# A change to a kernel

A Trainium2 kernel in raw Bass. Each change is traced through the code before it is run; then its result is given, and at the end why.

## The inputs

From the reference program:

~~~python
kernel_name = 'mk_xattn_ffn_d2_seqx_r4_0a30f8'
~~~

The reference program's inputs, by name, type and shape:

~~~text
x: float32 [16, 112, 256]
ctx_1024: float32 [16, 375, 256]
mask_BxS_bk1: bool [16, 112]
L0_xattn_Wq: float32 [256, 1024]
L0_xattn_Wk: float32 [256, 1024]
L0_xattn_Wv: float32 [256, 1024]
L0_xattn_Wo: float32 [1024, 256]
L0_xattn_bo: float32 [256]
L0_ffn_gate_w: float32 [2, 256]
L0_ffn_w1: float32 [2, 256, 1024]
L0_ffn_b1: float32 [2, 1024]
L0_ffn_w2: float32 [2, 1024, 256]
L0_ffn_b2: float32 [2, 256]
L0_ffn_sw1: float32 [256, 1024]
L0_ffn_sb1: float32 [1024]
L0_ffn_sw2: float32 [1024, 256]
L0_ffn_sb2: float32 [256]
L1_ffn_weight_int8: int8 [256, 256]
L1_ffn_weight_scale: float32 [256, 1]
L1_ffn_bias: float32 [256]
~~~

## The kernel

This version passes the check below. Parts that the changes do not touch are left out, as marked.

~~~python
from contextlib import ExitStack
import concourse.bass as bass
from concourse import mybir
F32 = mybir.dt.float32
F32R = mybir.dt.float32r
BF16 = mybir.dt.bfloat16
I8 = mybir.dt.int8
U8 = mybir.dt.uint8
I32 = mybir.dt.int32
ALU = mybir.AluOpType
ACT = mybir.ActivationFunctionType
AX = mybir.AxisListType
P = 128
LN_EPS = 1e-5
QUANT_EPS = 1e-5
NEG_BIG = 1e9
QMAX = 127.0
# ... lines 18 to 23 stand in the diff
def positive(value):
    return value > 0 if isinstance(value, int) else True
def build_program(nc, x, ctx_t, ctx_n, row_mask, wq, wk, wv, wo, bo, gate, ffn_up, ffn_b1, ffn_down, ffn_b2,
                  w_int8, w_scale, q_bias, out):
    S, B, D = x.shape
# ... lines 29 to 41 left out
    XSCALE = D ** -0.5
    assert JT * CJ == C and CJ <= P and S <= P and INNER == 2 * 512 and H * S <= 4 * 512
    GB = 4
    NG = B // GB
# ... lines 46 to 48 left out
    SLOTS = NG + 1
    ROWS = SLOTS * GT
    SHARED_W, FIRST_W, SECOND_W = 0, 1, 2
    SEGMENTS = [("shared", 0), ("shared", 1), ("slot", 0), ("slot", SLOTS - 1)] + \
               [("slot", i) for i in range(1, SLOTS - 1)] + [("shared", 2), ("shared", 3)]
    assert NG == 4
    NS = len(SEGMENTS)
    SLOT_ORDER = [i for kind, i in SEGMENTS if kind == "slot"]
    FIRST_SLOT = [kind for kind, _ in SEGMENTS].index("slot")
    CHOSEN = SLOTS - 2
    def segment_weights(s):
        kind, _ = SEGMENTS[s]
        return SHARED_W if kind == "shared" else (FIRST_W, SECOND_W)[(s - FIRST_SLOT) % 2]
    def is_slot(s):
        return 0 <= s < NS and SEGMENTS[s][0] == "slot"
    with ExitStack() as ctx:
        def sb(name, shape, dt=F32, stack=ctx):
            return stack.enter_context(nc.sbuf_tensor(name, shape, dt))
        def sem(name):
            return ctx.enter_context(nc.semaphore(name))
        bank = [ctx.enter_context(nc.psum_tensor(f"bank{i}", [P, 512], F32)) for i in range(8)]
        bank_b = [bank[6 + i][:, :].bitcast(BF16) for i in range(2)]
        heads_bank = [bank[6], bank[7]]
        x_all = sb("x_all", [S, B, D])
        ident = sb("ident", [P, P])
        ident_b = sb("ident_b", [P, P], BF16)
# ... lines 75 to 90 stand in the diff
        gate_in = sb("gate_in", [P, KT, 2])
        gate_diff = sb("gate_diff", [P, KT])
        gate_row = sb("gate_row", [S, D])
        gate_work = sb("gate_work", [P, D])
# ... lines 95 to 105 left out
        place = sb("place", [S, B], I32)
        place_now = sb("place_now", [S, 1], I32)
        mask_words = sb("mask_words", [S, B // 4], I32)
# ... lines 109 to 113 left out
        xn = [sb(f"xn{i}", [S, D])[:, :] for i in range(2)]
        extreme = sb("extreme", [S, 2, B])
# ... lines 116 to 152 left out
                heads_t = sb("heads_t", [P, PAIRS, S], F32, shared)
            heads_hi = sb("heads_hi", [P, PAIRS, S], F32R, attn)
        with ExitStack() as ffn:
            xs_hi, xs_lo = ([sb(f"xs_{n}{e}", [P, KT, GT], F32R, ffn) for e in range(2)] for n in ("hi", "lo"))
            ffn_weights(FIRST_W, ffn)
            ffn_weights(SECOND_W, ffn)
            hid = [sb(f"hid{i}", [P, GT], F32, ffn) for i in range(2)]
            hid_hi, hid_lo = ([sb(f"hid_{n}{i}", [P, GT], F32R, ffn) for i in range(3)] for n in ("hi", "lo"))
            y_t = sb("y_t", [P, KT, GT], F32, ffn)
            xn_more = sb("xn_more", [S, 2 * D], F32, ffn)
            xn += [xn_more[:, i * D:(i + 1) * D] for i in range(2)]
            rows_in = [sb(f"rows_in{i}", [S, GB, D], F32, ffn) for i in range(2)]
            y_rows = [sb(f"y_rows{i}", [S, 2 * D], F32, ffn) for i in range(2)]
            idle_hid = sb("idle_hid", [P, 2, MT], F32, ffn)
            idle_pair = sb("idle_pair", [P, 2, MT, 2], F32R, ffn)
            idle_row = sb("idle_row", [2, 2 * D], F32, ffn)
            b2_both = sb("b2_both", [P, KT], F32, ffn)
            b2_expert = sb("b2_expert", [P, 2, KT], F32, ffn)
            second = sb("second", [P, CHOSEN], F32, ffn)
            first = sb("first", [P, CHOSEN], F32, ffn)
            which = sb("which", [P, CHOSEN], I32, ffn)
            b1_slot = sb("b1_slot", [P, CHOSEN, MT], F32, ffn)
# ... lines 175 to 181 stand in the diff
        out_t = [sb(f"out_t{i}", [P, KT, GT]) for i in range(NG)]
        ratio = [sb(f"ratio{i}", [S, GB * D]) for i in range(2)]
        xi = [sb(f"xi{i}", [S, GB, D], BF16) for i in range(3)]
        xi_t = [sb(f"xi_t{i}", [P, KT, GT], BF16) for i in range(2)]
# ... lines 186 to 221 left out
        xn_ready = [sem(f"xn_ready{i}") for i in range(3)]
# ... lines 223 to 263 left out
        rows_hi = sem("rows_hi")
        y_rows_ready = sem("y_rows_ready")
        stored = [sem(f"stored{i}") for i in range(2)]
# ... lines 267 to 272 stand in the diff
        up_ready = sem("up_ready")
        relu_ready = sem("relu_ready")
        hid_rounded = sem("hid_rounded")
# ... lines 276 to 294 left out
        extreme_step = sem("extreme_step")
# ... lines 296 to 313 left out
        def turn_y_stage(s):
            if s + 1 == FIRST_SLOT or s == NS - 1:
                return 4
            return 3 if s == NS - 2 else 6
# ... lines 318 to 331 left out
        def y_banks(s):
            if s == NS - 1:
# ... lines 334 to 339 left out
        class Units:
            def __init__(self, pair, r):
                if isinstance(pair, int) and pair == 0 and r < 4:
                    self.queries, self.before, self.rounded = 1, (4 * r, 4 * r), 5 * r
                else:
                    self.queries = 2 if r % 4 < 2 else 0
                    self.before = (7 * pair + 2 + (0, 4, 8, 11, 14)[r], 9 * pair - 2 + (0, 5, 10, 14, 18)[r])
                    self.rounded = 10 * pair + (0, 6, 12, 16, 20)[r]
# ... lines 348 to 359 left out
            def first(self, which):
                return next(k for step in self.steps() for k in step if k % 2 == which)
# ... lines 362 to 384 left out
        for c in range(2):
            for src, hi, lo in ((wk, wk_hi, wk_lo), (wv, wv_hi, wv_lo)):
                half = slice(512 * c, 512 * c + 512)
                PIECES.append((src[:, :, half], hi[:, :, half], lo[:, :, half],
# ... lines 389 to 432 left out
        def _(eng):
# ... lines 434 to 438 left out
            def load_wq(c):
                half = slice(512 * c, 512 * c + 512)
                eng.dma_start(wq_sb[:, :, half], wq[:, :, half]).then_inc(wq_loaded[c], 16)
            eng.dma_start(x_all[:, 0:GB, :], x[:, 0:GB, :]).then_inc(x_loaded[0], 16)
# ... lines 443 to 452 left out
            eng.dma_start(x_all[:, GB:B, :], x[:, GB:B, :]).then_inc(x_loaded[1], 16)
# ... lines 454 to 465 left out
            eng.dma_start(routed.rearrange("(a s) d -> s a d", s=S),
                          xn[1].rearrange("s (a d) -> s a d", a=1).broadcast_to([S, ROWS // S, D])) \
# ... lines 468 to 542 left out
            for i in range(NG):
# ... lines 544 to 548 left out
            eng.wait_ge(out_stored, 16 * 2 * NG)
        @block.gpsimd
        def _(eng):
# ... lines 552 to 554 left out
            eng.affine_select(out=ident[:, :], in_=ident[:, :], compare_op=ALU.not_equal, fill=1.0, base=0,
# ... lines 556 to 558 left out
            eng.affine_select(out=ident_b[:, :], in_=ident_b[:, :], compare_op=ALU.not_equal, fill=1.0, base=0,
                              pattern=[[-1, P]], channel_multiplier=1).then_inc(ident_b_ready, 1)
            eng.memset(xn[1], 0.0).then_inc(blank_ready, 1)
# ... lines 562 to 566 left out
            eng.iota(place[:, :], pattern=[[S, B]], base=0, channel_multiplier=1).then_inc(pool_step, 1)
            eng.wait_ge(pool_step, 5)
            eng.affine_select(out=upto[:, :], in_=upto[:, :], compare_op=ALU.is_ge, fill=0.0, base=0,
# ... lines 570 to 572 left out
            eng.tensor_scalar(from_end[:, :], token[:, :], -1.0, float(ROWS), ALU.mult, ALU.add).then_inc(lists_ready, 1)
            def add_bo(b):
                eng.wait_ge(xn_ready[0], b + 1)
                eng.tensor_tensor(x_all[:, b, :], x_all[:, b, :], bo_row[:, :], ALU.add).then_inc(bo_added, 1)
            def batch(b, last=False):
                for c, u in ((0, 2 * b), (1, 2 * b + 1)):
                    for s in range(HH):
# ... lines 580 to 586 left out
                        eng.tensor_tensor(probs[s][:, :], probs[s][:, :], row_rcp[:, s:s + 1].broadcast_to([S, C]),
                                          ALU.mult).then_inc(probs_ready, 1)
                        if scattering:
                            scatter(b - 2, xn[1])
# ... lines 591 to 602 left out
            scatter(B - 2, xn[1])
            scatter(B - 1, xn[0])
# ... lines 605 to 609 left out
                    eng.indirect_dma_start(y_back[g % 2][:, j, :], None, answers,
                                           bass.IndirectOffsetOnAxis(place[:, b:b + 1], 0)) \
                       .then_inc(gathered[g % 2], 16)
            for h in range(2):
# ... lines 614 to 619 stand in the diff
            eng.wait_ge(scale_step, 4)
            eng.tensor_scalar(out_scale[:, :], ws_col[:, :], x_scale[:, 0:1], None, ALU.mult) \
               .then_inc(out_scale_ready, 1)
        @block.scalar
        def _(eng):
            def piece_hi(i, h=None):
# ... lines 626 to 629 left out
                else:
                    eng.wait_ge(*piece_loaded(i))
                    for k in range(2) if h is None else (h,):
# ... lines 633 to 641 left out
            def unit(f, k, cf, odd):
                eng.wait_ge(proj_ready[k % 2], f.count(k))
                if k <= Q_UNIT:
                    ps, dest = queries(f, k, odd)
                    eng.activation(dest(q_parts[cf], 0), ps, ACT.Copy, scale=SCALE).then_inc(hi_ready, 1)
# ... lines 647 to 664 left out
            def exponential(visit, v, i):
                r = QUAD * v + i
                eng.wait_ge(max_ready, QUAD * visit + i + 1)
                eng.activation(probs[r][:, :], SCORE_BANKS[i][0:S, 0:C], ACT.Exp,
                               bias=neg_max[:, r:r + 1], accum_out=row_sum[:, r:r + 1]).then_inc(exp_ready, 1)
            def batch(pair, odd, first=False, last=False):
                b = pair + odd
                for c, u, project, _, units, later_units in halves(pair, odd, last):
                    steps = later_units.steps()
                    for v in range(2):
# ... lines 675 to 697 left out
                        elif v == 1 and t is not None:
# ... lines 699 to 703 left out
                        half = half_of(b, c, v, 0)
                        if half and half[0] == "up":
                            piece_hi(FFN_PIECE, half[1])
                        elif half:
                            raw, hi, _, rounded, _ = attention_weights(half[0])
                            if half[0] == "wo":
                                eng.wait_ge(weights_split, FFN_PIECE)
                                eng.wait_ge(wo_loaded, 16)
                            eng.activation(piece_half(hi, half[1]), piece_half(raw, half[1]), ACT.Copy) \
# ... lines 713 to 735 left out
            def group_out(g):
                for i in range(2):
                    eng.wait_ge(xn_turned[2], 2 * g + i + 1)
                    for j in range(2):
                        o = eng.activation(xn_t[:, :, GB * g + 2 * i + j, :],
# ... lines 741 to 753 stand in the diff
                k = s - FIRST_SLOT
                return b1_col[:, 1 + k, m:m + 1] if k < 2 else b1_slot[:, k - 2, m:m + 1]
            def output_bias(s, k):
# ... lines 757 to 760 left out
            def y_out(s):
# ... lines 762 to 766 left out
                for k in range(KT):
                    eng.activation(y_t[:, k, :], down_banks(s)[k][:, 0:GT], ACT.Identity, bias=output_bias(s, k)) \
# ... lines 769 to 781 left out
            def relu(s, m):
# ... lines 783 to 788 left out
                bias = hidden_bias(s, m)
                o = eng.activation(hid[n % 2][:, :], bank[n % 3][:, 0:GT], ACT.Relu, bias=bias)
                if not is_slot(s):
                    o = eng.activation(hid_hi[n % 3][:, :], bank[n % 3][:, 0:GT], ACT.Relu, bias=bias)
                o.then_inc(relu_ready, 1)
            eng.wait_ge(mask_ready, 1)
            for s in range(NS):
                for m in range(MT):
# ... lines 797 to 805 left out
                    if s >= 1 and m == Y_OUT:
                        y_out(s - 1)
                    if m == turn_y_stage(s) + 1 and is_slot(s - 1):
# ... lines 809 to 816 stand in the diff
                eng.wait_ge(energy_ready, t + 1)
                if t >= 2:
                    eng.wait_ge(p2_turned, t - 1)
                eng.activation(energy[t % 2], energy_bank(t)[0:S, 0:C], ACT.Identity,
                               scale=XSCALE, bias=mask_bias[:, t:t + 1]).then_inc(masked_ready, 1)
            def soft(t):
                j = t % HH
                eng.wait_ge(neg_ready, t + 1)
                eng.activation(attn_p[t % 2], energy[t % 2], ACT.Exp, bias=neg_max[:, j:j + 1],
                               accum_out=row_sum[:, j:j + 1]).then_inc(p2_ready, 1)
            def attn_out(t):
                eng.wait_ge(p2_turned, t + 1)
                eng.activation(attn_t[t % 2][:, :, :], turned_bank(t)[0:CJ, 0:JT * S]
# ... lines 830 to 844 stand in the diff
                    eng.wait_ge(clip_ready, i - 1)
                for j in range(VECTOR_RATIOS[i], GB):
                    b = GB * i + j
                    o = eng.activation(ratio[i % 2][:, j * D:(j + 1) * D], x_all[:, b, :], ACT.Identity,
                                       scale=ratio_scale[:, b:b + 1], bias=ratio_shift[:, b:b + 1])
# ... lines 850 to 856 left out
            def answers_out(i):
                for part in (slice(0, GT),) if i < NG - 1 else (slice(0, 2 * S), slice(2 * S, GT)):
                    for k in range(KT):
                        eng.wait_ge(acc_ready, KT * i + k + 1)
                        eng.activation(out_t[i][:, k, part], bank[2 * (i % 2) + k][:, part], ACT.Identity,
                                       scale=out_scale[:, k:k + 1], bias=qb_col[:, k:k + 1]).then_inc(out_t_ready, 1)
# ... lines 863 to 873 left out
            xi_out(NG - 1)
            answers_out(NG - 2)
            answers_out(NG - 1)
        @block.vector
        def _(eng):
            def piece_lo(i, h=None):
# ... lines 880 to 883 left out
                else:
                    for k in range(2) if h is None else (h,):
# ... lines 886 to 896 left out
            def norm_stats(norm, j, b):
                eng.bn_stats(norm.stats[:, j, :], x_all[:, b, :]).then_inc(norm.step, 1)
            def norm_moments(norm, j):
                eng.bn_aggr(norm.moments[:, j, :], norm.stats[:, j, :]).then_inc(norm.step, 1)
            def norm_op(norm, base, i, cols):
                var, half, term, bits, rstd = (t[:, cols] for t in (norm.var, norm.half, norm.term, norm.bits,
                                                                    norm.rstd))
                if i != 1:
                    eng.wait_ge(norm.step, base + i)
                if i == 0:
                    o = eng.tensor_scalar(var, norm.moments[:, cols, 1], LN_EPS, None, ALU.add)
                elif i == 1:
                    o = eng.tensor_scalar(half, norm.moments[:, cols, 1], LN_EPS, -0.5, ALU.add, ALU.mult)
                elif i == 2:
                    o = eng.tensor_scalar(bits, var.bitcast(I32), 1, None, ALU.arith_shift_right)
                elif i == 3:
                    o = eng.tensor_scalar(bits, bits, -1.0, RSQRT_MAGIC, ALU.mult, ALU.add)
                elif cols == slice(0, 1):
                    if i % 3 == 1:
                        o = eng.tensor_scalar(term, rstd, rstd, None, ALU.mult)
                    elif i % 3 == 2:
                        o = eng.tensor_scalar(term, term, half, None, ALU.mult)
                    else:
                        o = eng.tensor_scalar(rstd, term, 1.5, rstd, ALU.add, ALU.mult)
                elif i % 3 == 1:
                    o = eng.tensor_tensor(term, rstd, rstd, ALU.mult)
                elif i % 3 == 2:
                    o = eng.tensor_tensor(term, term, half, ALU.mult)
                else:
                    o = eng.scalar_tensor_tensor(out=rstd, in0=term, scalar=1.5, in1=rstd, op0=ALU.add, op1=ALU.mult)
                o.then_inc(norm.step, 1)
            def norm_batches(norm, base, first, n):
                for b in range(first, first + n):
                    norm_stats(norm, b, b)
                eng.wait_ge(norm.step, base + n)
                for b in range(first, first + n):
                    norm_moments(norm, b)
                for i in range(NORM_OPS):
                    norm_op(norm, base + 2 * n, i, slice(first, first + n))
                eng.wait_ge(norm.step, base + 2 * n + NORM_OPS)
            def gate_choice(b, rows):
                eng.wait_ge(xn_ready[1], b + 1)
                eng.scalar_tensor_tensor(out=gate_work[0:S, :], in0=rows, scalar=1.0, in1=gate_row[:, :], op0=ALU.mult,
                                         op1=ALU.mult, accum_out=gate_sum[:, 0:1]).then_inc(gate_summed, 1)
                eng.wait_ge(gate_summed, b + 1)
                eng.tensor_scalar(chosen[:, 0:1], gate_sum[:, 0:1], 0.0, None, ALU.is_gt).then_inc(chosen_ready, 1)
            def find_place(b, psum):
                eng.wait_ge(counted, b + 1)
                eng.scalar_tensor_tensor(out=rank[:, 0:1], in0=psum[0:S, COUNT_COL:COUNT_COL + 1], scalar=-1.0,
                                         in1=token[:, bass.ds(b, 1)], op0=ALU.mult, op1=ALU.add) \
                   .then_inc(rank_ready, 1)
                eng.tensor_tensor(chosen_sum[:, 0:1], chosen_sum[:, 0:1], chosen[:, 0:1], ALU.add) \
                   .then_inc(sum_ready, 1)
                eng.wait_ge(rank_ready, b + 1)
                for dest in (place_now[:, :], place[:, bass.ds(b, 1)]):
                    o = eng.scalar_tensor_tensor(out=dest, in0=chosen[:, 0:1], scalar=from_end[:, bass.ds(b, 1)],
                                                 in1=rank[:, 0:1], op0=ALU.mult, op1=ALU.add)
                o.then_inc(place_ready, 1)
            def normalise(which, norm, b, j, dest):
                return eng.tensor_scalar(dest, x_all[:, b, :], norm.moments[:, j, 0:1],
                                         norm.rstd[:, bass.ds(j, 1)], ALU.subtract, ALU.mult) \
                          .then_inc(xn_ready[which], 1)
            eng.wait_ge(x_loaded[0], 16)
            norm_batches(norm1, 0, 0, 1)
            normalise(0, norm1, 0, 0, xn[0])
            ctx_rest(0, 0)
            piece_lo(0)
            def pair_rest(t, e):
                eng.wait_ge(xn_t_ready[0], t + 1)
                cols = slice(e * S, (e + 1) * S)
                eng.tensor_tensor(xq_lo[:, :, cols], TOKENS_BANK[:, 0:KT * S].rearrange("p (k s) -> p k s", k=KT),
                                  xq_hi[:, :, cols].bitcast(F32), ALU.subtract).then_inc(xq_split, 1)
            def unit_lo(f, k, cf, odd):
                eng.wait_ge(hi_ready, f.hi_count(k))
                if k <= Q_UNIT:
                    ps, dest = queries(f, k, odd)
                    eng.scalar_tensor_tensor(out=dest(q_parts[cf], 1), in0=ps, scalar=SCALE,
                                             in1=dest(q_parts[cf], 0).bitcast(F32), op0=ALU.mult, op1=ALU.subtract) \
# ... lines 975 to 979 left out
            def largest_scores(visit, v, i):
                eng.wait_ge(scores_ready, QUAD * visit + i + 2)
                for k in range(i, i + 2):
                    r = QUAD * v + k
                    eng.tensor_reduce(neg_max[:, r:r + 1], SCORE_BANKS[k][0:S, 0:C], AX.X, ALU.max, negate=True) \
# ... lines 985 to 1009 left out
            def batch(pair, odd, first=False, last=False):
# ... lines 1011 to 1013 left out
                for c, u, project, bf, units, later_units in halves(pair, odd, last):
                    steps = later_units.steps()
                    for v in range(2):
# ... lines 1017 to 1032 left out
                        if c == 1 and v == 0 and not first and not last:
                            norm_stats(norm2, 0, b - 1)
                            eng.wait_ge(norm2.step, (2 + NORM_OPS) * (b - 1) + 1)
# ... lines 1036 to 1041 left out
                        half = half_of(b, c, v, 1)
                        if half and half[0] == "up":
                            piece_lo(FFN_PIECE, half[1])
                        elif half:
                            raw, hi, lo, rounded, split = attention_weights(half[0])
                            eng.wait_ge(rounded, half[1] + 1)
                            eng.tensor_tensor(piece_half(lo, half[1]), piece_half(raw, half[1]),
                                              piece_half(hi, half[1]).bitcast(F32), ALU.subtract).then_inc(split, 1)
# ... lines 1050 to 1067 left out
                        if c == 1 and not first and not last:
                            norm2_steps(b - 1, 7 * v + 4, min(7 * v + 7, NORM_OPS))
                        if c == 1 and v == 1 and not first and not last:
                            eng.wait_ge(norm2.step, (2 + NORM_OPS) * (b - 1) + 2 + NORM_OPS)
# ... lines 1072 to 1075 left out
                            normalise(1, norm2, b - 1, 0, xn[1])
# ... lines 1077 to 1083 left out
                        if c == 0 and v == 0 and later:
                            gate_choice(b - 2, xn[1])
# ... lines 1086 to 1096 left out
            def norm2_steps(b, start, stop):
                for i in range(start, stop):
                    norm_op(norm2, (2 + NORM_OPS) * b + 2, i, slice(0, 1))
            def norm1_steps(n):
                base, rest = 2 * GB + 2 * NORM_OPS, B - GB
                if n == 1:
                    eng.wait_ge(x_loaded[1], 16)
                if 1 <= n <= 6:
                    for b in range(GB + (n - 1) * rest // 6, GB + n * rest // 6):
                        norm_stats(norm1, b, b)
                if n == 7:
                    eng.wait_ge(norm1.step, base + rest)
                    for b in range(GB, B):
                        norm_moments(norm1, b)
                if 8 <= n <= 12:
                    for i in range(3 * (n - 8), min(3 * (n - 8) + 3, NORM_OPS)):
                        norm_op(norm1, base + 2 * rest, i, slice(GB, B))
                if n == 13:
                    eng.wait_ge(norm1.step, base + 2 * rest + NORM_OPS)
            norm_batches(norm1, 2 + NORM_OPS, 1, GB - 1)
# ... lines 1117 to 1131 left out
            eng.tensor_scalar(mask_bias[:, :], mask_u8, 1.0, NEG_BIG, ALU.subtract, ALU.mult).then_inc(mask_ready, 1)
# ... lines 1133 to 1137 left out
            LAST = slice(B - 2, B)
            def finish_attention(n):
                base = (2 + NORM_OPS) * (B - 2)
                if n == 0:
                    norm_stats(norm2, 0, B - 2)
                if n == 1:
                    x_update(B - 1, 2 * B - 1, MISC_BANK)
                    eng.wait_ge(x_added, 2 * B)
                    norm_stats(norm2, 1, B - 1)
                    eng.wait_ge(norm2.step, base + 2)
                    for j in range(2):
                        norm_moments(norm2, j)
                if 2 <= n < 4:
                    done = 7 * (n - 2)
                    for i in range(done, min(done + 7, NORM_OPS)):
                        norm_op(norm2, base + 4, i, slice(0, 2))
                if n == 4:
                    eng.wait_ge(norm2.step, base + 4 + NORM_OPS)
                    eng.wait_ge(scattered, 16 * (B - 2))
                    for j in range(2):
                        normalise(1, norm2, B - 2 + j, j, xn[1 - j])
                    for j in range(2):
                        eng.wait_ge(xn_ready[1], B - 1 + j)
                        eng.wait_ge(gate_summed, B - 2 + j)
                        eng.scalar_tensor_tensor(out=gate_work[0:S, :], in0=xn[1 - j], scalar=1.0, in1=gate_row[:, :],
                                                 op0=ALU.mult, op1=ALU.mult, accum_out=gate_sum[:, j:j + 1]) \
# ... lines 1164 to 1173 left out
                if n == 6:
                    eng.tensor_tensor(offset[:, :], chosen[:, :], from_end[:, LAST], ALU.mult).then_inc(rank_ready, 1)
# ... lines 1176 to 1179 left out
                    eng.tensor_tensor(place[:, LAST], offset[:, :], rank[:, :], ALU.add).then_inc(place_ready, 1)
            def choose_experts():
# ... lines 1182 to 1186 left out
                eng.tensor_scalar(which[:, :], second[:, :], 1.0, None, ALU.add).then_inc(which_ready, 1)
                eng.tensor_scalar(first[:, :], second[:, :], -1.0, 1.0, ALU.mult, ALU.add).then_inc(which_step, 1)
                eng.wait_ge(which_step, CHOSEN + 1)
                for i in range(CHOSEN):
                    eng.tensor_scalar(b1_part[:, i, :], b1_col[:, 1, :], first[:, i:i + 1], None, ALU.mult) \
                       .then_inc(which_step, 1)
                for i in range(CHOSEN):
                    eng.wait_ge(which_step, CHOSEN + 2 + i)
                    o = eng.scalar_tensor_tensor(out=b1_slot[:, i, :], in0=b1_col[:, 2, :], scalar=second[:, i:i + 1],
                                                 in1=b1_part[:, i, :], op0=ALU.mult, op1=ALU.add)
                o.then_inc(which_ready, 1)
            def expert_biases():
                eng.tensor_tensor(b2_both[:, :], b2_part[:, 1, :], b2_part[:, 2, :], ALU.add).then_inc(which_step, 1)
                eng.wait_ge(which_step, 2 * CHOSEN + 2)
                eng.wait_ge(idle_ready, 2)
                for e in range(2):
                    eng.tensor_tensor(b2_expert[:, e, :], IDLE_BANK[:, (1 - e) * KT:(1 - e) * KT + KT], b2_both[:, :],
                                      ALU.add).then_inc(which_step, 1)
                eng.wait_ge(which_step, 2 * CHOSEN + 4)
                for i in range(CHOSEN):
                    eng.tensor_scalar(b2_part2[:, i, :], b2_expert[:, 0, :], first[:, i:i + 1], None, ALU.mult) \
                       .then_inc(which_step, 1)
                for i in range(CHOSEN):
                    eng.wait_ge(which_step, 2 * CHOSEN + 5 + i)
                    o = eng.scalar_tensor_tensor(out=b2_slot[:, i, :], in0=b2_expert[:, 1, :], scalar=second[:, i:i + 1],
                                                 in1=b2_part2[:, i, :], op0=ALU.mult, op1=ALU.add)
# ... lines 1213 to 1219 left out
            def y_update(s):
                _, g = SEGMENTS[s]
                for i in range(2):
                    eng.wait_ge(y_turned, 2 * s + i + 1)
                    xg = x_all[:, GB * g + 2 * i:GB * g + 2 * i + 2, :]
# ... lines 1225 to 1231 stand in the diff
                xg = x_all[:, GB * g:GB * g + GB, :]
# ... lines 1233 to 1253 stand in the diff
                    eng.wait_ge(relu_ready, n + 1)
                    if is_slot(s):
                        eng.tensor_copy(hid_hi[n % 3][:, :], hid[n % 2][:, :]).then_inc(hid_rounded, 1)
                        eng.wait_ge(hid_rounded, MT * (s - FIRST_SLOT) + m + 1)
# ... lines 1258 to 1270 left out
                    if m == turn_y_stage(s) + 1 and s >= 1 and not is_slot(s - 1):
                        y_update(s - 1)
                    if m == turn_rows_stage(s) + 1 and is_slot(s + 1):
                        rows_rest(s + 1)
                    if m == 5 and s in (NS - 3, NS - 2):
                        if s == NS - 2:
# ... lines 1277 to 1294 stand in the diff
                eng.wait_ge(masked_ready, t + 1)
                j = t % HH
                eng.tensor_reduce(neg_max[:, j:j + 1], energy[t % 2], AX.X, ALU.max, negate=True) \
                   .then_inc(neg_ready, 1)
            def rcp2(t):
# ... lines 1300 to 1302 left out
            def update(t):
                eng.wait_ge(mix_ready, t + 1)
                eng.wait_ge(rcp2_ready, t + 1)
                j = t % HH
# ... lines 1307 to 1322 stand in the diff
                    largest(t + 1)
                if t >= B:
                    eng.wait_ge(x2_added, t - 2)
                    last_stats(t - 3)
# ... lines 1327 to 1330 left out
                    rcp2(t - 1)
                if 3 <= t < B:
                    eng.wait_ge(x2_added, t - 2)
                    last_stats(t - 3)
                    if t >= 4:
                        last_moments(t - 4)
                if t == 1:
                    y_update(NS - 1)
                if t == 2:
# ... lines 1340 to 1356 stand in the diff
            last_moments(B - 1)
            eng.wait_ge(norm4.step, 2 * B)
# ... lines 1359 to 1376 stand in the diff
            eng.scalar_tensor_tensor(out=mean_rstd[:, :], in0=norm4.moments[:, :, 0], scalar=-1.0,
                                     in1=norm4.rstd[:, :], op0=ALU.mult, op1=ALU.mult).then_inc(scale_step, 1)
            eng.wait_ge(all_max, 1)
            eng.tensor_scalar(x_scale[:, :], abs_all[:, :], 1.0 / QMAX, QUANT_EPS, ALU.mult, ALU.max) \
# ... lines 1381 to 1384 left out
            for dest, per_token in ((ratio_scale, norm4.rstd), (ratio_shift, mean_rstd[:, :])):
                eng.tensor_scalar(dest[:, :], per_token, x_scale_rcp[0:S, 0:1], None, ALU.mult) \
                   .then_inc(scale_step, 1)
            def own_ratios(i):
                if i >= 2:
                    eng.wait_ge(clip_ready, i - 1)
                for j in range(VECTOR_RATIOS[i]):
                    b = GB * i + j
                    eng.tensor_scalar(ratio[i % 2][:, j * D:(j + 1) * D], x_all[:, b, :],
                                      norm4.moments[:, b, 0:1], ratio_scale[:, b:b + 1],
                                      ALU.subtract, ALU.mult).then_inc(own_ratio_ready, 1)
            def quantise(i):
# ... lines 1397 to 1404 left out
                eng.tensor_scalar(xi[i % 3][:, :, :].rearrange("s g d -> s (g d)"), ratio[i % 2][:, :],
                                  ROUND_MAGIC, ROUND_MAGIC, ALU.add, ALU.subtract).then_inc(clip_ready, 1)
            def add_answers(i):
                for h in range(2):
                    b = GB * i + 2 * h
                    eng.wait_ge(out_turned, 2 * i + h + 1)
                    eng.tensor_tensor(result[i][:, 2 * D * h:2 * D * h + 2 * D].rearrange("s (b d) -> s b d", b=2),
                                      x_all[:, b:b + 2, :], bank[4 + h][0:S, :].rearrange("s (b d) -> s b d", b=2),
                                      ALU.add).then_inc(result_ready, 1)
# ... lines 1414 to 1416 left out
            for i in range(NG):
                quantise(i)
                if i + 2 < NG:
                    own_ratios(i + 2)
            for i in range(NG):
                add_answers(i)
        @block.tensor
        def _(eng):
            def turn_tokens(which, b, psum, rows=None):
                eng.wait_ge(xn_ready[which], b + 1)
                rows = xn[which] if rows is None else rows
# ... lines 1428 to 1482 left out
            def quad_scores(visit, units, c, v, odd):
# ... lines 1484 to 1487 left out
                heads = [slice(DH * e, DH * e + DH) for e in range(2)]
# ... lines 1489 to 1700 left out
            def turn_group(g):
                if g >= 1:
                    eng.wait_ge(y_added, 2 * NG)
                    eng.wait_ge(xn_t_ready[2], 2 * g)
                for i in range(2):
                    eng.wait_ge(xn_ready[2], GB * g + 2 * i + 2)
# ... lines 1707 to 1832 left out
            def turn_answers(i):
                for h in range(2):
                    eng.wait_ge(out_t_ready, KT * (i + 1) if i < NG - 1 else KT * (i + 1 + h))
# ... lines 1836 to 1896 left out
~~~

## The check

Each version is built for the chip and then run in the instruction-level simulator with its race detector on. The run must end, and the outputs must be finite and agree with the reference within bounds. A version can fail by a data race, a semaphore race, a deadlock, NaN or inf, wrong values, a read of memory that it has not written, or a refusal by the build. The simulator fills memory that was never written with NaN and refuses most reads of bytes that still belong to an earlier tile. The race detector takes semaphore waits and drains, with what follows from them, as order. Queue order serves between TensorE's matmuls and transposes, except in the row-tile case below; on another engine it does not order a compute instruction's write after an earlier compute instruction's read, whatever the distance. It also counts as data races, when nothing orders them, two engines on one PSUM bank and 32-partition quadrant, reads included; two matmuls from different row tiles of one tiling mode into one bank and quadrant; and two Pool instructions in which different Q7 cores both read or both write the same 16 partitions, the cores being counted from each operand's start partition. A wait on an engine's compute instruction covers its earlier compute instructions. Most reads of SBUF or PSUM bytes last written under another tensor's name are refused, padding included.

## Change 1, to the kernel above

~~~diff
--- before.py
+++ after.py
@@ -18,6 +18,8 @@
 ROUND_MAGIC = 1.5 * 2.0 ** 23
 RSQRT_MAGIC = float(0x5F3759DF)
 NORM_OPS = 13
+SEED_OPS = 4
+POOL_ROOTS = 2
 def split_products(pairs):
     (a_hi, a_lo), (b_hi, b_lo) = pairs
     return ((a_hi, b_hi), (a_hi, b_lo), (a_lo, b_hi))
@@ -75,16 +77,21 @@
         bo_row = sb("bo_row", [S, D])
         xn_t = sb("xn_t", [P, KT, B, S])
         class Norm:
-            def __init__(self, name, n):
-                self.stats = sb(f"{name}_stats", [S, n, 6])
-                self.moments = sb(f"{name}_moments", [S, n, 2])
-                self.var = sb(f"{name}_var", [S, n])
-                self.half = sb(f"{name}_half", [S, n])
-                self.bits = sb(f"{name}_bits", [S, n], I32)
+            def __init__(self, name, n, like=None):
+                if like is None:
+                    self.stats = sb(f"{name}_stats", [S, n, 6])
+                    self.moments = sb(f"{name}_moments", [S, n, 2])
+                    self.var = sb(f"{name}_var", [S, n])
+                    self.half = sb(f"{name}_half", [S, n])
+                    self.bits = sb(f"{name}_bits", [S, n], I32)
+                    self.term = sb(f"{name}_term", [S, n])
+                else:
+                    self.stats, self.moments, self.var = like.stats, like.moments, like.var
+                    self.half, self.bits, self.term = like.half, like.bits, like.term
                 self.rstd = self.bits[:, :].bitcast(F32)
-                self.term = sb(f"{name}_term", [S, n])
                 self.step = sem(f"{name}_step")
-        norm1, norm2, norm3, norm4 = Norm("norm1", B), Norm("norm2", 2), Norm("norm3", GB), Norm("norm4", B)
+        norm1, norm2, norm4 = Norm("norm1", B), Norm("norm2", 2), Norm("norm4", B)
+        norm3 = Norm("norm3", B, norm1)
         b1_col = sb("b1_col", [P, 3, MT])
         b2_part = sb("b2_part", [P, 3, KT])
         b2_col = sb("b2_col", [P, KT])
@@ -175,7 +182,7 @@
             b2_slot = sb("b2_slot", [P, CHOSEN, KT], F32, ffn)
             b1_part = sb("b1_part", [P, CHOSEN, MT], F32, ffn)
             b2_part2 = sb("b2_part2", [P, CHOSEN, KT], F32, ffn)
-            shift3 = sb("shift3", [S, GB], F32, ffn)
+            shift3 = sb("shift3", [S, B], F32, ffn)
             wi_words = sb("wi_words", [P, KT, D // 4], I32, ffn)
             wi_raw = wi_words[:, :, :].rearrange("p k n -> p (k n)").bitcast(I8)
         y_back = rows_in
@@ -267,6 +274,7 @@
         gathered = [sem(f"gathered{i}") for i in range(2)]
         y_merged = sem("y_merged")
         norm3_ready = sem("norm3_ready")
+        root_step = sem("root_step")
         late_loaded = sem("late_loaded")
         xs_step = sem("xs_step")
         xs_ready = sem("xs_ready")
@@ -614,6 +622,25 @@
                 eng.wait_ge(stored[h], 16 * SLOTS)
             for g in range(NG):
                 gather(g)
+            for g in range(POOL_ROOTS, NG):
+                cols = slice(GB * g, GB * g + GB)
+                half, term, rstd = (t[:, cols] for t in (norm3.half, norm3.term, norm3.rstd))
+                base = 14 * (g - POOL_ROOTS)
+                eng.wait_ge(norm3.step, (2 * GB + NORM_OPS) * POOL_ROOTS + (2 * GB + SEED_OPS) * (g - POOL_ROOTS + 1))
+                for i in range(3):
+                    if i:
+                        eng.wait_ge(root_step, base + 4 * i)
+                    eng.tensor_tensor(term, rstd, rstd, ALU.mult).then_inc(root_step, 1)
+                    eng.wait_ge(root_step, base + 4 * i + 1)
+                    eng.tensor_tensor(term, term, half, ALU.mult).then_inc(root_step, 1)
+                    eng.wait_ge(root_step, base + 4 * i + 2)
+                    eng.tensor_scalar(term, term, 1.5, None, ALU.add).then_inc(root_step, 1)
+                    eng.wait_ge(root_step, base + 4 * i + 3)
+                    eng.tensor_tensor(rstd, rstd, term, ALU.mult).then_inc(root_step, 1)
+                eng.wait_ge(root_step, base + 12)
+                eng.tensor_tensor(term, norm3.moments[:, cols, 0], rstd, ALU.mult).then_inc(root_step, 1)
+                eng.wait_ge(root_step, base + 13)
+                eng.tensor_scalar(shift3[:, cols], term, -1.0, None, ALU.mult).then_inc(root_step, 1)
             eng.wait_ge(scale_step, 2)
             eng.partition_all_reduce(abs_all[:, :], abs_row[:, :], P, bass.bass_isa.ReduceOp.max).then_inc(all_max, 1)
             eng.wait_ge(late_loaded, 16 * 3)
@@ -741,13 +768,17 @@
                                            group_banks(g)[i][:, j * KT * S:(j + 1) * KT * S]
                                            .rearrange("p (k s) -> p k s", k=KT), ACT.Copy)
                     o.then_inc(xn_t_ready[2], 1)
-            def normalise_group(g):
-                eng.wait_ge(norm3_ready, g + 1)
+            def normalise_group(g, h):
+                if g < POOL_ROOTS:
+                    eng.wait_ge(norm3_ready, g + 1)
+                else:
+                    eng.wait_ge(root_step, 14 * (g - POOL_ROOTS + 1))
                 if g >= 1:
                     eng.wait_ge(xn_turned[2], 2 * g)
-                for j in range(GB):
-                    eng.activation(xn[j], x_all[:, GB * g + j, :], ACT.Identity, scale=norm3.rstd[:, j:j + 1],
-                                   bias=shift3[:, j:j + 1]).then_inc(xn_ready[2], 1)
+                for j in (2 * h, 2 * h + 1):
+                    b = GB * g + j
+                    eng.activation(xn[j], x_all[:, b, :], ACT.Identity, scale=norm3.rstd[:, b:b + 1],
+                                   bias=shift3[:, b:b + 1]).then_inc(xn_ready[2], 1)
             def hidden_bias(s, m):
                 if not is_slot(s):
                     return b1_col[:, 0, m:m + 1]
@@ -809,8 +840,8 @@
                         y_rows_out(s - 1)
                     if m == turn_rows_stage(s) + 1 and is_slot(s + 1):
                         rows_out(s + 1)
-                    if s == NS - 1 and m == 5:
-                        normalise_group(0)
+                    if s == NS - 1 and m in (5, 6):
+                        normalise_group(0, m - 5)
             group_out(0)
             y_out(NS - 1)
             def masked(t):
@@ -830,15 +861,15 @@
                                .rearrange("p (j s) -> p j s", j=JT), ACT.Copy).then_inc(p2_t_ready, 1)
             masked(0)
             for t in range(B):
-                if t + 1 < B:
-                    masked(t + 1)
                 if t >= 1:
                     attn_out(t - 1)
                 soft(t)
-                if t % GB == 1 and t // GB + 1 < NG:
-                    normalise_group(t // GB + 1)
                 if t % GB == 2 and t // GB + 1 < NG:
                     group_out(t // GB + 1)
+                if t + 1 < B:
+                    masked(t + 1)
+                if t % GB < 2 and t // GB + 1 < NG:
+                    normalise_group(t // GB + 1, t % GB)
             attn_out(B - 1)
             def ratios(i):
                 if i >= 2:
@@ -1225,7 +1256,7 @@
                     eng.tensor_tensor(xg, xg, y_banks(s)[i][0:S, :].rearrange("s (b d) -> s b d", b=2), ALU.add) \
                        .then_inc(y_added, 1)
             def norm3_base(g):
-                return (2 * GB + NORM_OPS) * g
+                return (2 * GB + NORM_OPS) * min(g, POOL_ROOTS) + (2 * GB + SEED_OPS) * max(g - POOL_ROOTS, 0)
             def norm3_merge(g):
                 eng.wait_ge(gathered[g % 2], 16 * GB * (g // 2 + 1))
                 eng.wait_ge(y_added, 2 * (g + 1))
@@ -1233,21 +1264,21 @@
                 eng.tensor_tensor(xg, xg, y_back[g % 2][:, :, :], ALU.add).then_inc(y_merged, 1)
             def norm3_stats(g):
                 eng.wait_ge(y_merged, g + 1)
-                for j in range(GB):
-                    norm_stats(norm3, j, GB * g + j)
+                for b in range(GB * g, GB * g + GB):
+                    norm_stats(norm3, b, b)
             def norm3_moments(g):
                 eng.wait_ge(norm3.step, norm3_base(g) + GB)
-                if g >= 1:
-                    eng.wait_ge(xn_ready[2], GB * g)
-                for j in range(GB):
-                    norm_moments(norm3, j)
+                for b in range(GB * g, GB * g + GB):
+                    norm_moments(norm3, b)
             def norm3_ops(g, start, stop):
+                cols = slice(GB * g, GB * g + GB)
                 for i in range(start, min(stop, NORM_OPS)):
-                    norm_op(norm3, norm3_base(g) + 2 * GB, i, slice(0, GB))
+                    norm_op(norm3, norm3_base(g) + 2 * GB, i, cols)
                 if stop >= NORM_OPS:
                     eng.wait_ge(norm3.step, norm3_base(g + 1))
-                    eng.scalar_tensor_tensor(out=shift3[:, :], in0=norm3.moments[:, :, 0], scalar=-1.0,
-                                             in1=norm3.rstd, op0=ALU.mult, op1=ALU.mult).then_inc(norm3_ready, 1)
+                    eng.scalar_tensor_tensor(out=shift3[:, cols], in0=norm3.moments[:, cols, 0], scalar=-1.0,
+                                             in1=norm3.rstd[:, cols], op0=ALU.mult, op1=ALU.mult) \
+                       .then_inc(norm3_ready, 1)
             for s in range(NS):
                 for m in range(MT):
                     n = MT * s + m
@@ -1277,18 +1308,19 @@
                             eng.wait_ge(xn_t_ready[1], B)
                         split_shared(s + 1)
                     if s == NS - 1:
+                        if m == 2:
+                            norm3_merge(0)
                         if m == 3:
-                            norm3_merge(0)
                             norm3_stats(0)
                             norm3_moments(0)
-                            norm3_ops(0, 0, 5)
                         if m == 4:
-                            norm3_ops(0, 5, NORM_OPS)
+                            norm3_ops(0, 0, 9)
                         if m == 5:
+                            norm3_ops(0, 9, NORM_OPS)
+                        if m == 6:
                             norm3_merge(1)
-                        if m == 6:
+                        if m == 7:
                             norm3_stats(1)
-                        if m == 7:
                             norm3_moments(1)
                             norm3_ops(1, 0, NORM_OPS)
             def largest(t):
@@ -1307,16 +1339,17 @@
                 eng.scalar_tensor_tensor(out=x_all[:, t, :], in0=mixed_bank(t)[0:S, 0:D],
                                          scalar=row_rcp[:, j:j + 1], in1=x_all[:, t, :],
                                          op0=ALU.mult, op1=ALU.add).then_inc(x2_added, 1)
-            def largest_x(t, e):
-                eng.tensor_reduce(extreme[:, e, t:t + 1], x_all[:, t, :], AX.X, (ALU.max, ALU.min)[e]) \
+            def largest_x(t, n, e):
+                eng.tensor_reduce(extreme[:, e, t:t + n], x_all[:, t:t + n, :], AX.X, (ALU.max, ALU.min)[e]) \
                    .then_inc(extreme_step, 1)
             def last_moments(t):
                 eng.wait_ge(norm4.step, max(2 * t, 1))
                 norm_moments(norm4, t)
             def last_stats(t):
                 norm_stats(norm4, t, t)
-                for e in range(2):
-                    largest_x(t, e)
+                if t % 2 == 1 or t == B - 2:
+                    for e in range(2):
+                        largest_x(t - t % 2, 1 + t % 2, e)
             largest(0)
             for t in range(B + 2):
                 if t + 1 < B:
@@ -1340,17 +1373,19 @@
                     eng.wait_ge(late_loaded, 16 * 3)
                     eng.wait_ge(down_ready, NS)
                     eng.tensor_copy(wi[:, :, :].rearrange("p k n -> p (k n)"), wi_raw).then_inc(scale_step, 1)
-                if t // GB < NG - 2:
-                    g = t // GB + 2
-                    if t % GB == 0:
-                        norm3_merge(g)
-                    if t % GB == 1:
-                        norm3_stats(g)
-                    if t % GB == 2:
-                        norm3_moments(g)
-                        norm3_ops(g, 0, 5)
-                    if t % GB == 3:
-                        norm3_ops(g, 5, NORM_OPS)
+                if t == 0:
+                    norm3_merge(2)
+                    norm3_stats(2)
+                if t == 1:
+                    norm3_moments(2)
+                    norm3_ops(2, 0, SEED_OPS)
+                if t == 3:
+                    norm3_merge(3)
+                if t == 4:
+                    norm3_stats(3)
+                if t == 5:
+                    norm3_moments(3)
+                    norm3_ops(3, 0, SEED_OPS)
             eng.wait_ge(x2_added, B)
             norm_stats(norm4, B - 1, B - 1)
             last_moments(B - 2)
@@ -1359,18 +1394,18 @@
             for i in range(NORM_OPS):
                 norm_op(norm4, 2 * B, i, slice(0, B))
                 if i in (2, 4):
-                    largest_x(B - 1, i // 2 - 1)
+                    largest_x(B - 1, 1, i // 2 - 1)
                 if i == 10:
-                    eng.wait_ge(extreme_step, 2 * B)
+                    eng.wait_ge(extreme_step, B + 2)
                     for e in range(2):
                         eng.tensor_tensor(extreme[:, e, :], extreme[:, e, :], norm4.moments[:, :, 0],
                                           ALU.subtract).then_inc(extreme_step, 1)
             eng.wait_ge(norm4.step, 2 * B + NORM_OPS)
-            eng.wait_ge(extreme_step, 2 * B + 2)
+            eng.wait_ge(extreme_step, B + 4)
             for e in range(2):
                 eng.tensor_tensor(extreme[:, e, :], extreme[:, e, :], norm4.rstd[:, :], ALU.mult) \
                    .then_inc(extreme_step, 1)
-            eng.wait_ge(extreme_step, 2 * B + 4)
+            eng.wait_ge(extreme_step, B + 6)
             eng.wait_ge(abs_zeroed, 1)
             eng.tensor_reduce(abs_row[0:S, :], extreme[:, :, :], AX.XY, ALU.max, apply_absolute_value=True) \
                .then_inc(scale_step, 1)
~~~

### Trace

1. Hunks in order.
 - Constants SEED_OPS = 4 and POOL_ROOTS = 2.
 - `norm3 = Norm("norm3", B, norm1)` borrows norm1's stats, moments, var, half, bits and term, and keeps its own `step`.
 - `shift3` grows to [S, B].
 - Semaphore `root_step` is new.
 - Pool runs the Newton steps and the shift for groups 2 and 3.
 - `normalise_group(g, h)` does two batches per call.
 - The Scalar loop moves `masked(t + 1)` behind `soft(t)` and `group_out`.
 - `norm3_base` and the column ranges change, and the `xn_ready[2]` wait goes.
 - The merges move.
 - `largest_x` takes pairs, and the `extreme_step` counts change.

2. Sizes. NG = 4 and GB = 4, so B = 16. All norm1 tensors have 16 columns, so group g uses 4g to 4g+3. `norm3.rstd` is the same `bits` view, so the tensor's name does not change between writer and reader.

3. Does reuse of norm1's bytes race? norm1's arithmetic ends with Vector's wait `base + 2 * rest + NORM_OPS`. The later `normalise(0, norm1, ...)` reads moments and rstd on Vector. Tensor takes its rows after `xn_ready[0]`, and Vector's score and attention waits follow from that. Vector reaches norm3 only at the last FFN segment, after waiting on those products. Ordered by waits.

4. norm3.step counts. norm3_base(0..4) is 0, 21, 42, 54, 66.
 - Group 0: stats reach 4, moments 8, ops 21. The split 0..8 and 9..12 keeps `base + i`.
 - Group 1: 21 to 42, where the wait for `norm3_base(2)` = 42 fits.
 - Group 2: stats 46, moments 50, four seed ops 54.
 - Group 3: 58, 62, 66.
 - Pool waits 42 + 12·1 = 54, then 42 + 12·2 = 66. Both match.
 - Can group 3's stats meet the 54 early? Those increments come from the same in-order Vector queue behind the `bits` op, so the 54th is the seed op's.

5. Pool arithmetic. Vector ops 0..3 leave var, half = -0.5(var+eps), and the seed in bits. Pool then does term = rstd², term·half, +1.5, rstd·term, three times. This equals ops 4..12. Then term = mean·rstd and shift = -term. Increments are 12 + 2 = 14. Waits are base+4i+1, +2, +3 within round i, base+4 and base+8 between rounds, and base+12, base+13. Each op that reads the previous result has a wait, the in-place ones included. Group 3 has base 14. Its first multiply has no root_step wait, but it touches columns 12..15 while group 2's last ops touch columns 8..11, so it needs none. All operands are SBUF, fp32 and start at partition 0, so each Q7 core keeps its own 16 partitions. Scalars are immediates. Legal.

6. Vector against Pool. After 54, Vector writes columns 12..15 of stats, moments, var, half and bits, while Pool works on 8..11 of half, term, bits and moments. Disjoint bytes. Pool's read of half column 8 is covered because 54 comes after op 1's increment.

7. Scalar reads. For g = 0 and 1, `norm3_ready` ≥ g+1 follows the shift op. For g = 2 and 3, root_step 14 and 28 cover the final rstd (12th op) and the shift (14th). The merged x_all is covered through norm3.step: Pool waited on Vector, and Scalar waits on Pool. Biases read `shift3[:, b]`, with b = 4g + j matching the written columns.

8. Removed wait `xn_ready[2] >= GB * g`. It protected rstd and shift3 against rewriting, and those columns are now distinct. Did it also protect x_all against `update(t)`? update waits `mix_ready`, which depends on attention over the turned xn, and turn_group waits `xn_ready[2]` up to `GB * g + 4`. That closes x_all.

9. Merges. merge(0) moves to s = 8, m = 2 and needs gathered[0] ≥ 64. The last slot is segment 6. Its rows are output at s = 7, m = 4 (`turn_y_stage(7)` = 3), so nothing in the gather chain needs Vector at s = 8. merge(1) at m = 6 keeps its place, so y_merged 2 is still issued before the attention loop. merge(2) at t = 0 needs y_added 6, and y_update(7) ran at s = 8, m = 5. merge(3) at t = 3 needs y_added 8, and y_update(8) ran at t = 1.

10. Pool blocking. Pool leaves the gathers, waits 54 (Vector t = 1) and 66 (Vector t = 5). Scalar needs root_step 14 at t = 4 and 28 at t = 8. To reach its t = 5, Vector needs `largest(6)`, so masked(6), which Scalar issues at t = 5. Before that, Scalar needs group 2's roots at t = 4, whose seeds were issued at Vector t = 1. For group 3, Vector t = 5 must finish before Scalar's t = 8 call ends, and the latest masked it needs is masked(6). No cycle.

11. Scalar reordering. soft(t) needs `neg_ready` t+1. `largest(t)` runs first in Vector's iteration t-1 and needs masked(t), issued in Scalar iteration t-1. For t = 0, `largest(0)` stands before the loop. masked(t+1) then writes `energy[(t+1) % 2]`, read by soft(t-1), and `p2_turned` covers that.

12. Can group_out before masked(3) hang? At t = 2 Scalar waits on turn_group(1), which needs y_added 8. That comes from Vector t = 1, after largest(2), so masked(2) from Scalar t = 1. Its xn_ready[2] 6 and 8 come from Scalar t = 0 and 1. Its printed waits ask for no later masked. masked(4) is Scalar t = 3, after group_out(1). For g = 2, the mix bank matters: if mix(5) needed update(4), Vector iteration 6 would need masked(7). `mixed_bank(t)` takes an index, but its map and Tensor's loop are left out, so this stays open.

13. turn_group(0) with the second half at m = 6: its xn_ready[2] 4 follows relu(6). The place of Tensor's call is left out, while Scalar's `group_out(0)` stands after the loop. The printed lines show no wait against it.

14. extreme. last_stats runs for 0..14. Odd t = 1..13 gives seven pairs, 14 increments. t = 14 gives `largest_x(14, 1, e)`, 2 more, total 16 = B. Batch 15 adds 2, so 18 = B + 2. The next stages give 20 and 22, matching. A reduce of [S, 2, D] over X fills two columns. Both rows of x_all are updated, since x2_added ≥ t+1 is waited.

15. Space. norm3's own tensors go (4·24 + 4·8 + 4·16 = 192 bytes), and shift3 adds 48. Total use falls. shift3 stays in the ffn part near its end. Later tensors' exact places are left out, but their offset relative to shift3's start is unchanged, and shift3 was already read until group 3.

16. Weighing. Counts, columns and cross-engine reads close. The riskiest new access is Pool's in-place rstd beside Scalar's read, closed by `eng.wait_ge(root_step, 14 * (g - POOL_ROOTS + 1))`. The remaining doubt is Tensor's unseen order against the moved masked and split normalise. The forecast is a pass.

Verdict before the run: it passes the check (chance of passing: 83 in 100).

### Result

The version passed the check.

## Why change 1 passed

A near version was refused by the build:

~~~text
AssertionError: ran out of SBUF while allocating tensor heads_t (dt.float32[128, 4, 112]); need 1792B, have 1600B (base=227744, top=229344)
  line 1906, in kernel: build_program(nc, *args)
  line 156, in build_program: heads_t = sb("heads_t", [P, PAIRS, S], F32, shared)
  line 69, in sb: return stack.enter_context(nc.sbuf_tensor(name, shape, dt))
~~~

From that version to this one (the hunks that bear on the fault; 14 others are left out):

~~~diff
--- before.py
+++ after.py
@@ -79,14 +78,19 @@
         xn_t = sb("xn_t", [P, KT, B, S])
         class Norm:
-            def __init__(self, name, n):
-                self.stats = sb(f"{name}_stats", [S, n, 6])
-                self.moments = sb(f"{name}_moments", [S, n, 2])
-                self.var = sb(f"{name}_var", [S, n])
-                self.half = sb(f"{name}_half", [S, n])
-                self.bits = sb(f"{name}_bits", [S, n], I32)
+            def __init__(self, name, n, like=None):
+                if like is None:
+                    self.stats = sb(f"{name}_stats", [S, n, 6])
+                    self.moments = sb(f"{name}_moments", [S, n, 2])
+                    self.var = sb(f"{name}_var", [S, n])
+                    self.half = sb(f"{name}_half", [S, n])
+                    self.bits = sb(f"{name}_bits", [S, n], I32)
+                    self.term = sb(f"{name}_term", [S, n])
+                else:
+                    self.stats, self.moments, self.var = like.stats, like.moments, like.var
+                    self.half, self.bits, self.term = like.half, like.bits, like.term
                 self.rstd = self.bits[:, :].bitcast(F32)
-                self.term = sb(f"{name}_term", [S, n])
                 self.step = sem(f"{name}_step")
-        norm1, norm2, norm3, norm4 = Norm("norm1", B), Norm("norm2", 2), Norm("norm3", B), Norm("norm4", B)
+        norm1, norm2, norm4 = Norm("norm1", B), Norm("norm2", 2), Norm("norm4", B)
+        norm3 = Norm("norm3", B, norm1)
         b1_col = sb("b1_col", [P, 3, MT])
         b2_part = sb("b2_part", [P, 3, KT])
~~~

The tightest place was SBUF. Each group's norm now keeps its own columns, so norm3 has 16 columns (B = 16) where it had 4. As separate tensors, without padding, that costs 384 + 128 + 4·64 = 768 bytes per partition, against 192 before.

The near version did this with `Norm("norm3", B)`. The build refused it while placing `heads_t`: "need 1792B, have 1600B", 192 bytes short. The line that keeps the passing version right is `norm3 = Norm("norm3", B, norm1)`. Its `else` branch takes `like.stats`, `like.moments`, `like.var`, `like.half`, `like.bits` and `like.term`. Giving back 768 bytes would leave about 2368 where 1792 are needed (not run as a sum; padding left aside). The limit comes from the message, the sizes from the code.

Sharing is sound only if norm1 is finished. Its tensors have the same 16 columns and the same names, so no read crosses names. The printed `norm1_steps` ends with a wait for all its steps, and norm3 starts in the last FFN segment. `self.step` stays separate, so norm3's counts start at 0: 21, 42, 54, 66. The near version stopped in the build, so its run says nothing about the order of instructions.

On a chip. No chip run of this version is shown, and a pass in the simulator leaves that open.

The trace in hindsight. The forecast was right. Step 15 decided the space question with its 192 bytes released, and step 3 the reuse; steps 4 to 7 closed the counts and the Pool handover.

Step 9 is false in "merge(1) at m = 6 keeps its place": the diff moves it from m == 5 to m == 6. Its y_added and gather reasoning still stands. Step 15's "their offset relative to shift3's start is unchanged" is false for `wi_words`, which follows `shift3` and moves by 48 bytes before padding.

Steps 3, 12 and 13 rested partly on left-out lines: the remaining norm1 readers, the mix bank map and Tensor's order. The pass settles the doubts of steps 12 and 13 for this simulator run.

To carry over. When a change widens per-group scratch into per-batch columns in a nearly full SBUF, add up the new bytes that live beside the attention tensors. If it borrows a finished norm's tensors instead, check equal width, a separate semaphore and the old norm's last reader.
